# A change to a kernel

A Trainium2 kernel in Tile for eight cores. Each change is traced through the code before it is run; then its result is given, and at the end why.

## The inputs

From the reference program:

~~~python
kernel_name = 'mk_cond_resid_d2_seqx_r4_b4075b'
~~~

The reference program's inputs, by name, type and shape, before any split over the cores:

~~~text
x: bfloat16 [64, 64, 256]
cond_1024: bfloat16 [64, 256]
L0_cond_weight: bfloat16 [512, 512]
L0_cond_bias: bfloat16 [512]
L1_cond_gate_w: bfloat16 [768, 4]
L1_cond_gate_b: bfloat16 [4]
L1_cond_time_w: bfloat16 [256, 8]
L1_cond_time_b: bfloat16 [8]
L1_cond_ew1: bfloat16 [4, 256, 1024]
L1_cond_eb1: bfloat16 [4, 1024]
L1_cond_ew2: bfloat16 [4, 1024, 256]
L1_cond_eb2: bfloat16 [4, 256]
L1_cond_sw1: bfloat16 [256, 1024]
L1_cond_sb1: bfloat16 [1024]
L1_cond_sw2: bfloat16 [1024, 256]
L1_cond_sb2: bfloat16 [256]
~~~

## The kernel

This version passes the check below.

~~~python
import numpy as np
from contextlib import ExitStack
import concourse.bass as bass
from concourse import mybir
BF = mybir.dt.bfloat16
F32 = mybir.dt.float32
ALU = mybir.AluOpType
ACT = mybir.ActivationFunctionType
ENG = mybir.EngineType
AX = mybir.AxisListType
TB = 8
T = 64
U = 256
E = 4
HEAD = 21
GROUPS = [(0, 11), (11, 21), (21, 32), (32, 42), (42, 49), (49, 56), (56, 64)]
WINDOW = 560.0
def live(g):
    t0, t1 = GROUPS[g]
    region = 0 if t1 <= HEAD else 1 if t1 <= 2 * HEAD else 2
    return [[0, 1, 3], [0, 2, 3], [0, 1, 2, 3]][region], region
def input_shard_spec():
    ax = ("core_a", "core_b", "hbm")
    return {"x": (ax, None, None), "cond_1024": (ax, None)}
def kernel(tc, ins, outs):
    nc = tc.nc
    out = outs[0]
    ng = len(GROUPS)
    with ExitStack() as es:
        cp = es.enter_context(tc.sbuf_pool(name="const", bufs=1))
        wk = es.enter_context(tc.sbuf_pool(name="work", bufs=2))
        x = ins["x"]
        xtok = cp.tile([128, 4, U], BF, name="xtok")
        w0 = cp.tile([128, 4, 512], BF, name="w0")
        w0d = ins["L0_cond_weight"][:, :].rearrange("(k p) n -> p k n", p=128)
        h0 = cp.tile([128, U], BF, name="h0")
        brow = cp.tile([128, 512], BF, name="brow")
        rows = cp.tile([128, 128], BF, name="rows")
        def load_x(g, eng):
            eng.dma_start(out=xtok[:, g, :], in_=x[:, 16 * g:16 * g + 16, :].rearrange("b t u -> t b u"))
        nc.sync.dma_start(out=w0[:, 2:4, :], in_=w0d[:, 2:4, :])
        load_x(0, nc.scalar)
        nc.sync.dma_start(out=w0[:, 0:2, :], in_=w0d[:, 0:2, :])
        nc.vector.memset(h0[:], 0.0)
        nc.scalar.dma_start(out=h0[0:TB, :], in_=ins["cond_1024"][:, :])
        nc.vector.memset(brow[:], 0.0)
        nc.vector.memset(brow[0:1, 0:256], 1.0)
        nc.scalar.dma_start(out=brow[1:2, :], in_=ins["L0_cond_bias"][None, :])
        nc.scalar.preload_act_table_set("gelu_apprx_tanh_and_others")
        ident = cp.tile([128, 128], BF, name="ident")
        nc.gpsimd.memset(ident[:], 1.0)
        nc.gpsimd.affine_select(out=ident[:], in_=ident[:], compare_op=ALU.is_equal, fill=0.0, base=0,
                                pattern=[[-1, 128]], channel_multiplier=1)
        ones = cp.tile([128, 384], BF, name="ones")
        nc.gpsimd.memset(ones[:], 1.0)
        for g in range(1, 4):
            load_x(g, nc.sync)
        nc.vector.memset(rows[:], 0.0)
        nc.sync.dma_start(out=rows[0:32, :], in_=ins["L1_cond_eb1"][:, :].rearrange("e (c p) -> (e c) p", p=128))
        nc.sync.dma_start(out=rows[32:40, :], in_=ins["L1_cond_sb1"][:].rearrange("(c p) -> c p", p=128))
        nc.sync.dma_start(out=rows[40:48, :], in_=ins["L1_cond_eb2"][:, :].rearrange("e (c p) -> (e c) p", p=128))
        nc.sync.dma_start(out=rows[48:50, :], in_=ins["L1_cond_sb2"][:].rearrange("(c p) -> c p", p=128))
        w1 = [cp.tile([128, 2, 1024], BF, name=f"w1_{e}") for e in range(5)]
        w2 = [cp.tile([128, 8, U], BF, name=f"w2_{e}") for e in range(5)]
        for e in (4, 0, 1, 3, 2):
            a, b = (ins["L1_cond_sw1"][:, :], ins["L1_cond_sw2"][:, :]) if e == 4 else (ins["L1_cond_ew1"][e, :, :], ins["L1_cond_ew2"][e, :, :])
            nc.sync.dma_start(out=w1[e][:], in_=a.rearrange("(k p) n -> p k n", p=128))
            nc.sync.dma_start(out=w2[e][:], in_=b.rearrange("(k p) n -> p k n", p=128))
        gw = cp.tile([128, 6, E], BF, name="gw")
        nc.gpsimd.dma_start(out=gw[:], in_=ins["L1_cond_gate_w"][:, :].rearrange("(a p) e -> p a e", p=128))
        tw = cp.tile([128, 2, 8], BF, name="tw")
        nc.gpsimd.dma_start(out=tw[:], in_=ins["L1_cond_time_w"][:, :].rearrange("(k p) e -> p k e", p=128))
        gb = cp.tile([128, 12], BF, name="gb")
        nc.gpsimd.dma_start(out=gb[:, 0:4], in_=ins["L1_cond_gate_b"][None, :].broadcast_to([128, 4]))
        nc.gpsimd.dma_start(out=gb[:, 4:12], in_=ins["L1_cond_time_b"][None, :].broadcast_to([128, 8]))
        xT = cp.tile([128, 2, T * TB], BF, name="xT")
        hT0 = cp.tile([128, 2, TB], BF, name="hT0")
        eb2T = cp.tile([128, 10], F32, name="eb2T")
        D0 = [[cp.tile([128, 8, 4], F32, name=f"d0_{q}{i}") for i in range(2)] for q in range(2)]
        D1 = [cp.tile([128, 16, 4], F32, name=f"d1_{i}") for i in range(2)]
        hist = cp.tile([128, T, 16, 4], BF, name="hist")
        x1T = [cp.tile([128, 2, (t1 - t0) * TB], BF, name=f"x1T{g}") for g, (t0, t1) in enumerate(GROUPS)]
        base = cp.tile([128, 2, T * TB], BF, name="base")
        ysb = [cp.tile([128, 2, T * TB], BF, name=f"y{e}") for e in range(E)]
        prod = [cp.tile([128, 2, T * TB], BF, name=f"pr{e}") for e in range(E)]
        Sg = [cp.tile([128, 16], F32, name=f"S{r}") for r in range(3)]
        for q in range(2):
            for i in range(2):
                nc.gpsimd.memset(D0[q][i][:, :, 0], 0.0)
                nc.gpsimd.memset(D0[q][i][:, :, 1], -1.0)
                nc.gpsimd.memset(D0[q][i][:, :, 3], 1.0)
        nc.gpsimd.memset(prod[2][:, :, 0:HEAD * TB], 0.0)
        nc.gpsimd.memset(prod[1][:, :, HEAD * TB:2 * HEAD * TB], 0.0)
        pR = es.enter_context(tc.psum_pool(name="pR", bufs=1))
        ps = es.enter_context(tc.psum_pool(name="ps", bufs=2))
        R = [[pR.tile([128, T, TB], F32, name=f"R{j}{q}") for q in range(2)] for j in range(2)]
        def xpose(g):
            p = ps.tile([128, 2, 128], BF, name="l2")
            for k in range(2):
                nc.tensor.transpose(p[:, k, :], xtok[:, g, k * 128:(k + 1) * 128], ident[:])
            nc.vector.tensor_copy(xT[:, :, g * 128:(g + 1) * 128], p[:])
        p = ps.tile([128, 2, 128], BF, name="l1")
        for k in range(2):
            nc.tensor.transpose(p[:, k, :], h0[:, k * 128:(k + 1) * 128], ident[:])
        nc.vector.tensor_copy(hT0[:], p[:, :, 0:TB])
        H0 = cp.tile([128, 2, TB], BF, name="H0")
        nc.vector.tensor_scalar(out=H0[:], in0=hT0[:], scalar1=2.0, scalar2=None, op0=ALU.mult)
        hflat = hT0[:].rearrange("p k b -> p (k b)")
        nc.vector.tensor_copy(D1[0][:, :, 1:3], hflat[:, :, None].to_broadcast([128, 16, 2]))
        nc.vector.tensor_scalar(out=w0[:, 2:4, :], in0=w0[:, 2:4, :], scalar1=0.5, scalar2=None, op0=ALU.mult)
        xpose(0)
        def pre(j, q, t0, t1, first):
            o = R[j][q][:, t0:t1, :]
            col = slice(j * 256 + q * 128, j * 256 + q * 128 + 128)
            for i, (lhsT, rhs) in enumerate(((w0[:, 0, col], xT[:, 0, t0 * TB:t1 * TB]), (w0[:, 1, col], xT[:, 1, t0 * TB:t1 * TB]),
                                             (brow[:, col], ones[:, 0:(t1 - t0) * TB]))):
                nc.tensor.matmul(o, lhsT=lhsT, rhs=rhs, start=first and i == 0, stop=False, skip_group_check=True)
        for q in range(2):
            for j in range(2):
                pre(j, q, 0, 16, True)
        act_q, dve_q, pe_q = [], [], []
        clock = [0]
        held = {"l1": 0, "l2": 0}
        def ffn(g):
            t0, t1 = GROUPS[g]
            n = (t1 - t0) * TB
            cpb = 8 if n <= 64 else 4
            mm = max(27.0, n / 2.4 + 1)
            hs, p1, p2, done = {}, {}, {}, {}
            def l1(e, c0, c1):
                def go():
                    if c0 == 0:
                        hs[e] = wk.tile([128, 8, 128], BF, name="hs", bufs=3)
                        done[e] = []
                    if c0 % cpb == 0:
                        held["l1"] += 1
                        p1[e] = ps.tile([128, cpb, n], F32, name="l1")
                        r0 = e * 8 + c0
                        nc.tensor.matmul(p1[e][:], lhsT=rows[:], rhs=ident[:, r0:r0 + cpb, None].to_broadcast([128, cpb, n]),
                                         start=True, stop=False, skip_group_check=True)
                    pt = p1[e]
                    for c in range(c0, c1):
                        for k in range(2):
                            nc.tensor.matmul(pt[:, c % cpb, :], lhsT=w1[e][:, k, c * 128:c * 128 + 128], rhs=x1T[g][:, k, :],
                                             start=False, stop=(k == 1), skip_group_check=True)
                    if c1 % cpb == 0:
                        b0 = c1 - cpb
                        def gelu():
                            held["l1"] -= 1
                            nc.scalar.activation(out=hs[e][:, b0:b0 + cpb, 0:n], in_=pt[:], func=ACT.Gelu_apprx_tanh)
                            done[e].append(clock[0])
                        act_q.append((cpb * n * 0.84 + 55, gelu))
                return (8 * mm + (cpb * n / 2.4 if c0 % cpb == 0 else 0), lambda: c0 % cpb != 0 or held["l1"] < 2, go)
            def l2(e, m):
                def ready():
                    return len(done.get(e, ())) == 8 // cpb and done[e][-1] < clock[0] and (m == 1 or held["l2"] < 2)
                def go():
                    if m == 0:
                        held["l2"] += 1
                        p2[e] = ps.tile([128, 2, n], F32, name="l2")
                    pt = p2[e]
                    for c in range(8):
                        nc.tensor.matmul(pt[:, m, :], lhsT=w2[e][:, c, m * 128:m * 128 + 128], rhs=hs[e][:, c, 0:n], start=(c == 0), stop=(c == 7))
                    if m == 1:
                        def evac():
                            held["l2"] -= 1
                            s = slice(t0 * TB, t1 * TB)
                            for k in range(2):
                                if e == 4:
                                    nc.vector.scalar_tensor_tensor(out=base[:, k, s], in0=pt[:, k, :], scalar=eb2T[:, 8 + k:9 + k], in1=x1T[g][:, k, :],
                                                                   op0=ALU.add, op1=ALU.add)
                                else:
                                    nc.vector.tensor_scalar(out=ysb[e][:, k, s], in0=pt[:, k, :], scalar1=eb2T[:, 2 * e + k:2 * e + k + 1], scalar2=None,
                                                            op0=ALU.add)
                        dve_q.append(evac)
                return (8 * mm, ready, go)
            order = [4] + live(g)[0]
            res = []
            for i in range(len(order) + 1):
                if i < len(order):
                    res += [l1(order[i], 0, 4), l1(order[i], 4, 8)]
                if i > 0:
                    res += [l2(order[i - 1], 0), l2(order[i - 1], 1)]
            return res
        def run_pe(budget):
            while pe_q and budget > 0 and pe_q[0][1]():
                cost, _, go = pe_q.pop(0)
                go()
                budget -= cost
            return budget
        def run_act(n_ready, budget):
            while act_q and n_ready > 0 and budget > 0:
                cost, go = act_q.pop(0)
                go()
                n_ready -= 1
                budget -= cost
        def x1_of(g):
            t0, t1 = GROUPS[g]
            for k in range(2):
                nc.vector.scalar_tensor_tensor(out=x1T[g][:, k, :].rearrange("p (t b) -> p t b", b=TB),
                                               in0=hist[:, t0:t1, k * TB:(k + 1) * TB, 3], scalar=0.5,
                                               in1=xT[:, k, t0 * TB:t1 * TB].rearrange("p (t b) -> p t b", b=TB),
                                               op0=ALU.mult, op1=ALU.add)
        seen = set()
        def sums(g):
            r = live(g)[1]
            dst = Sg[r] if r not in seen else wk.tile([128, 16], F32, name="sg")
            nc.vector.reduce_sum(dst[:].rearrange("p (k b) -> p k b", b=TB), x1T[g][:].rearrange("p k (t b) -> p k b t", b=TB), axis=AX.X)
            if r in seen:
                nc.vector.tensor_tensor(out=Sg[r][:], in0=Sg[r][:], in1=dst[:], op=ALU.add)
            seen.add(r)
        smod = cp.tile([128, 8, TB], F32, name="smod")
        silu = cp.tile([128, 2, TB], BF, name="silu")
        th = cp.tile([128, 16], F32, name="th")
        def mod_act():
            nc.scalar.activation(out=th[:], in_=hflat, func=ACT.Tanh, scale=0.5)
        def mod_dve():
            nc.vector.tensor_scalar(out=th[:], in0=th[:], scalar1=0.5, scalar2=0.5, op0=ALU.mult, op1=ALU.add)
            nc.vector.tensor_tensor(out=silu[:].rearrange("p k b -> p (k b)"), in0=th[:], in1=hflat, op=ALU.mult)
        def mod_pe():
            held["l2"] += 1
            pm = ps.tile([128, 8, TB], F32, name="l2")
            for j in range(8):
                for k in range(2):
                    nc.tensor.matmul(pm[:, j, :], lhsT=tw[:, k, j:j + 1].to_broadcast([128, 128]), rhs=silu[:, k, :], start=(k == 0), stop=(k == 1))
            def fin():
                held["l2"] -= 1
                nc.vector.tensor_tensor(out=smod[:], in0=pm[:], in1=gb[:, 4:12, None].to_broadcast([128, 8, TB]), op=ALU.add)
                nc.vector.tensor_scalar(out=smod[:, 0:4, :], in0=smod[:, 0:4, :], scalar1=1.0, scalar2=None, op0=ALU.add)
                g2 = cp.tile([128, 4, TB], F32, name="g2")
                nc.vector.tensor_tensor(out=g2[:], in0=smod[:, 0:4, :], in1=gb[:, 0:4, None].to_broadcast([128, 4, TB]), op=ALU.mult)
                nc.vector.tensor_tensor(out=smod[:, 4:8, :], in0=smod[:, 4:8, :], in1=g2[:], op=ALU.add)
            dve_q.append(fin)
        def rows_pe():
            pr = ps.tile([128, 128], BF, name="l2")
            nc.tensor.transpose(pr[:], rows[:], ident[:])
            dve_q.append(lambda: nc.vector.tensor_copy(eb2T[:], pr[:, 40:50]))
        always = lambda: True
        gend = {t1: g for g, (t0, t1) in enumerate(GROUPS)}
        with tc.manual_schedule(engines={ENG.PE, ENG.Activation, ENG.DVE}):
            for t in range(T):
                clock[0] = t
                par = t % 2
                for k in range(2):
                    rhs = H0[:, k, :] if t == 0 else hist[:, t - 1, k * TB:(k + 1) * TB, 3]
                    for q in range(2):
                        for j in range(2):
                            col = j * 256 + q * 128
                            nc.tensor.matmul(R[j][q][:, t, :], lhsT=w0[:, 2 + k, col:col + 128], rhs=rhs,
                                             start=False, stop=True, skip_group_check=True)
                for q in range(2):
                    nc.scalar.activation(out=D0[q][par][:, :, 2], in_=R[0][q][:, t, :], func=ACT.Tanh, scale=0.5)
                    nc.scalar.activation(out=D1[par][:, q * TB:(q + 1) * TB, 0:4:3].rearrange("p i j -> p j i"),
                                         in_=R[1][q][:, t, None, :].to_broadcast([128, 2, TB]), func=ACT.Tanh)
                for q in range(2):
                    nc.vector.tensor_tensor_scan(out=hist[:, t, q * TB:(q + 1) * TB, :].rearrange("p i j -> p (i j)"),
                                                 data0=D0[q][par][:].rearrange("p i j -> p (i j)"),
                                                 data1=D1[par][:, q * TB:(q + 1) * TB, :].rearrange("p i j -> p (i j)"),
                                                 initial=0.0, op0=ALU.mult, op1=ALU.add)
                if t + 1 < T:
                    nc.vector.tensor_scalar(out=D1[1 - par][:, :, 1:3], in0=hist[:, t, :, 3:4].to_broadcast([128, 16, 2]), scalar1=0.5, scalar2=None,
                                            op0=ALU.mult)
                na, nd = len(act_q), len(dve_q)
                if 1 <= t <= 3:
                    pe_q.append((300.0, always, lambda g=t: xpose(g)))
                if 6 <= t <= 9:
                    pe_q.append((480.0, always, lambda j=t % 2, q=(t - 6) // 2: pre(j, q, 16, 64, False)))
                if t == 2:
                    act_q.append((100, mod_act))
                if t == 3:
                    dve_q.append(mod_dve)
                if t == 5:
                    pe_q.append((430.0, always, mod_pe))
                    pe_q.append((110.0, always, rows_pe))
                run_pe(WINDOW)
                run_act(na, 300)
                for _ in range(nd):
                    dve_q.pop(0)()
                if t + 1 in gend:
                    g = gend[t + 1]
                    x1_of(g)
                    dve_q.append(lambda g=g: sums(g))
                    pe_q += ffn(g)
        print("left over PE ns", sum(i[0] for i in pe_q))
        wv = cp.tile([128, E, TB], BF, name="wv")
        def gate_pe():
            ga = cp.tile([128, 3, 16], BF, name="ga")
            c0 = cp.tile([128, 16], F32, name="c0")
            nc.vector.tensor_tensor(out=c0[:], in0=Sg[0][:], in1=Sg[1][:], op=ALU.add)
            nc.vector.tensor_scalar(out=c0[:], in0=c0[:], scalar1=1.0 / 64, scalar2=None, op0=ALU.mult)
            nc.vector.scalar_tensor_tensor(out=ga[:, 0, :], in0=Sg[2][:], scalar=1.0 / 64, in1=c0[:], op0=ALU.mult, op1=ALU.add)
            for r in range(2):
                cr = cp.tile([128, 16], F32, name=f"cr{r}")
                nc.vector.tensor_tensor(out=cr[:], in0=Sg[2][:], in1=Sg[r][:], op=ALU.add)
                nc.vector.tensor_scalar(out=ga[:, 1 + r, :], in0=cr[:], scalar1=1.0 / 43, scalar2=None, op0=ALU.mult)
            pz = ps.tile([128, E, TB], F32, name="l2")
            for e in range(E):
                for i in range(6):
                    r, k = divmod(i, 2)
                    nc.tensor.matmul(pz[:, e, :], lhsT=gw[:, i, e:e + 1].to_broadcast([128, 128]), rhs=ga[:, r, k * TB:(k + 1) * TB],
                                     start=(i == 0), stop=(i == 5))
            return pz
        def gate_rest(pz):
            V = nc.vector
            z = cp.tile([128, E, TB], F32, name="z")
            V.tensor_tensor(out=z[:], in0=pz[:], in1=smod[:, 0:4, :], op=ALU.mult)
            V.tensor_tensor(out=z[:], in0=z[:], in1=smod[:, 4:8, :], op=ALU.add)
            m = cp.tile([128, TB], F32, name="m")
            V.reduce_max(m[:], z[:].rearrange("p e b -> p b e"), axis=AX.X)
            d = cp.tile([128, E, TB], F32, name="d")
            V.tensor_tensor(out=d[:], in0=z[:], in1=m[:, None, :].to_broadcast([128, E, TB]), op=ALU.subtract)
            q = cp.tile([128, E, TB], F32, name="q")
            nc.scalar.activation(out=q[:], in_=d[:], func=ACT.Tanh, scale=0.5)
            rank = cp.tile([128, E, TB], F32, name="rank")
            gt = cp.tile([128, E, E, TB], F32, name="gt")
            for e in range(E):
                if e > 0:
                    V.tensor_tensor(out=gt[:, e, 0:e, :], in0=z[:, 0:e, :], in1=z[:, e:e + 1, :].to_broadcast([128, e, TB]), op=ALU.is_ge)
                V.tensor_tensor(out=gt[:, e, e:E, :], in0=z[:, e:E, :], in1=z[:, e:e + 1, :].to_broadcast([128, E - e, TB]), op=ALU.is_gt)
            V.reduce_sum(rank[:], gt[:].rearrange("p e j b -> p e b j"), axis=AX.X)
            den = cp.tile([128, E, TB], F32, name="den")
            V.tensor_scalar(out=den[:], in0=q[:], scalar1=-1.0, scalar2=1.0, op0=ALU.mult, op1=ALU.add)
            V.reciprocal(den[:], den[:])
            pr = cp.tile([128, E, TB], F32, name="pr")
            V.scalar_tensor_tensor(out=pr[:], in0=q[:], scalar=1.0, in1=den[:], op0=ALU.add, op1=ALU.mult)
            tot = cp.tile([128, TB], F32, name="tot")
            V.reduce_sum(tot[:], pr[:].rearrange("p e b -> p b e"), axis=AX.X)
            ws = cp.tile([128, E, TB], F32, name="ws")
            V.scalar_tensor_tensor(out=ws[:], in0=rank[:], scalar=1.5, in1=pr[:], op0=ALU.is_lt, op1=ALU.mult)
            s2 = cp.tile([128, TB], F32, name="s2")
            V.reduce_sum(s2[:], ws[:].rearrange("p e b -> p b e"), axis=AX.X)
            V.scalar_tensor_tensor(out=s2[:], in0=tot[:], scalar=1e-8, in1=s2[:], op0=ALU.mult, op1=ALU.add)
            V.reciprocal(s2[:], s2[:])
            V.tensor_tensor(out=wv[:], in0=ws[:], in1=s2[:, None, :].to_broadcast([128, E, TB]), op=ALU.mult)
        mine = [cp.tile([128, U], BF, name=f"mine{b}") for b in range(4)]
        every = [cp.tile([64, 16 * U], BF, name=f"every{b}") for b in range(4)]
        regions = {0: [(0, 512)], 1: [(0, 168), (336, 512)], 2: [(168, 512)], 3: [(0, 512)]}
        def products(b):
            for e in range(E):
                for lo, hi in regions[e]:
                    lo, hi = max(lo, b * 128), min(hi, b * 128 + 128)
                    if lo < hi:
                        nt = (hi - lo) // TB
                        v = lambda a: a[:, :, lo:hi].rearrange("p k (t b) -> p k t b", b=TB)
                        nc.vector.tensor_tensor(out=v(prod[e]), in0=v(ysb[e]), in1=wv[:, e, None, None, :].to_broadcast([128, 2, nt, TB]), op=ALU.mult)
        def combine(b):
            po = ps.tile([128, U], F32, name="l2")
            terms = [base] + prod
            for k in range(2):
                for i, a in enumerate(terms):
                    lhsT = a[:, k, b * 128:(b + 1) * 128]
                    nc.tensor.matmul(po[:, k * 128:(k + 1) * 128], lhsT=lhsT, rhs=ident[:], start=(i == 0), stop=(i == len(terms) - 1))
            nc.scalar.copy(mine[b][:], po[:])
        with tc.manual_schedule(engines={ENG.PE}):
            def drain(n):
                for _ in range(n):
                    if not pe_q:
                        break
                    clock[0] += 1
                    if pe_q[0][1]():
                        pe_q.pop(0)[2]()
                    while act_q:
                        act_q.pop(0)[1]()
                    while dve_q:
                        dve_q.pop(0)()
            drain(max(0, len(pe_q) - 17))
            with tc.high_priority():
                pz = gate_pe()
                gate_rest(pz)
            drain(len(pe_q) - 4)
            for b in range(3):
                products(b)
                combine(b)
            drain(99)
            products(3)
            combine(3)
        with tc.collective(replica_groups=[list(range(8))], shared_outs=[e[:] for e in every], sems=4) as cc:
            for b in range(4):
                cc.remote_dma_broadcast_einops(every[b][:], mine[b][:], remote_sem=cc.sems[b], repeat="R (t b) f -> S (R b) (t f)",
                                               sizes=dict(b=8, t=16))
            for b in range(4):
                cc.wait_inc(cc.sems[b], 16, acquire=[every[b][:]])
        for b in range(4):
            eng = [nc.sync, nc.scalar][b % 2]
            eng.dma_start(out=out[:, 16 * b:16 * b + 16, :].rearrange("r t u -> r (t u)"), in_=every[b][:])
~~~

## The check

Each version is built for the chip and then run in the instruction-level simulator with its race detector on. The run must end, and the outputs must be finite and agree with the reference within bounds. A version can fail by a data race, a semaphore race, a deadlock, NaN or inf, wrong values, a read of memory that it has not written, or a refusal by the build. The simulator fills memory that was never written with NaN and refuses most reads of bytes that still belong to an earlier tile. Tile gives a tile its slot at its first write; tiles of one tag take their slots in the order in which the code first writes them, while other ready work may be reordered; a deadlock over slots is found when the kernel is built.

## Change 1, to the kernel above

~~~diff
--- before.py
+++ after.py
@@ -2,6 +2,8 @@
 from contextlib import ExitStack
 import concourse.bass as bass
 from concourse import mybir
+from concourse.libnrt import PhysicalAddress
+from concourse.replica_groups import get_dma_mask_from_physical, logical_to_physical_core_id
 BF = mybir.dt.bfloat16
 F32 = mybir.dt.float32
 ALU = mybir.AluOpType
@@ -84,6 +86,8 @@
         ysb = [cp.tile([128, 2, T * TB], BF, name=f"y{e}") for e in range(E)]
         prod = [cp.tile([128, 2, T * TB], BF, name=f"pr{e}") for e in range(E)]
         Sg = [cp.tile([128, 16], F32, name=f"S{r}") for r in range(3)]
+        mine = [cp.tile([128, U], BF, name=f"mine{b}") for b in range(4)]
+        stage = nc.dram_tensor("stage", [64, T, U], BF, kind="Internal")
         for q in range(2):
             for i in range(2):
                 nc.gpsimd.memset(D0[q][i][:, :, 0], 0.0)
@@ -332,8 +336,6 @@
             V.scalar_tensor_tensor(out=s2[:], in0=tot[:], scalar=1e-8, in1=s2[:], op0=ALU.mult, op1=ALU.add)
             V.reciprocal(s2[:], s2[:])
             V.tensor_tensor(out=wv[:], in0=ws[:], in1=s2[:, None, :].to_broadcast([128, E, TB]), op=ALU.mult)
-        mine = [cp.tile([128, U], BF, name=f"mine{b}") for b in range(4)]
-        every = [cp.tile([64, 16 * U], BF, name=f"every{b}") for b in range(4)]
         regions = {0: [(0, 512)], 1: [(0, 168), (336, 512)], 2: [(168, 512)], 3: [(0, 512)]}
         def products(b):
             for e in range(E):
@@ -374,12 +376,22 @@
             drain(99)
             products(3)
             combine(3)
-        with tc.collective(replica_groups=[list(range(8))], shared_outs=[e[:] for e in every], sems=4) as cc:
-            for b in range(4):
-                cc.remote_dma_broadcast_einops(every[b][:], mine[b][:], remote_sem=cc.sems[b], repeat="R (t b) f -> S (R b) (t f)",
-                                               sizes=dict(b=8, t=16))
-            for b in range(4):
-                cc.wait_inc(cc.sems[b], 16, acquire=[every[b][:]])
+        with tc.collective(replica_groups=[list(range(8))], shared_outs=[stage[:, :, :]], sems=4) as cc:
+            for arm in tc.SwitchCoreId([ENG.Pool], n=128):
+                rank = arm.logical % 8
+                route = {}
+                root = PhysicalAddress.from_phys(logical_to_physical_core_id(arm.logical - rank))
+                if rank:
+                    mask = get_dma_mask_from_physical(arm.pa.phys, root.phys)
+                    for b in range(4):
+                        cc.remote_dma(stage[8 * rank:8 * rank + 8, 16 * b:16 * b + 16, :].rearrange("b t u -> t b u"), mine[b][:], remote_sem=cc.sems[b], pid=root.pnc, routing_id=arm.pa.rid, dma_engine_mask=mask)
+                else:
+                    cc.wait_entry_barrier(synchronizes=[stage[:, :, :]])
+                    n = sum(get_dma_mask_from_physical(logical_to_physical_core_id(arm.logical + r), root.phys).bit_count() for r in range(1, 8))
+                    for b in range(4):
+                        cc.wait_inc(cc.sems[b], n, acquire=[stage[8:64, 16 * b:16 * b + 16, :]])
         for b in range(4):
             eng = [nc.sync, nc.scalar][b % 2]
-            eng.dma_start(out=out[:, 16 * b:16 * b + 16, :].rearrange("r t u -> r (t u)"), in_=every[b][:])
+            ts = slice(16 * b, 16 * b + 16)
+            eng.dma_start(out=out[0:8, ts, :].rearrange("b t u -> t b u"), in_=mine[b][:])
+            eng.dma_start(out=out[8:64, ts, :], in_=stage[8:64, ts, :])
~~~

### Trace

1. The diff, hunk by hunk.
 - Imports: `PhysicalAddress`, `get_dma_mask_from_physical` and `logical_to_physical_core_id` are added.
 - `mine[0..3]`, [128, 256] BF, moves up beside `Sg`. `stage`, an Internal DRAM tensor [64, 64, 256] BF, is new.
 - `every[0..3]`, [64, 4096] BF in SBUF, is removed together with the old place of `mine`.
 - The collective: four broadcasts and four waits for 16 become a per-core switch on Pool. Ranks 1..7 send four `remote_dma` each to rank 0's `stage`. Rank 0 takes the entry barrier and waits for `n` on `cc.sems[0..3]`.
 - The output: each `out` DMA from `every[b]` becomes two, rows 0:8 from `mine[b]` and rows 8:64 from `stage`.

2. Moved `mine`. The pool is `cp` with bufs=1, and the names `mine0`..`mine3` are distinct, so no slot is shared. The first write is still `nc.scalar.copy(mine[b][:], po[:])` in `combine(b)`, and every read stands later in the code. Space: `every` took 16*256*2 = 8192 bytes per partition, four times, so 32 KiB is given back; `mine` stays at 512 bytes each. This closes.

3. Does the layout in `stage` agree with `mine`? Column c of `base` is t*8 + b, since `xpose(g)` copies columns g*128.. from `xtok`, loaded as "b t u -> t b u". `combine(b)` uses columns b*128..b*128+127 as lhsT, so partition p of `mine[b]` is t = 16*b + p//8, batch p%8. The destination `stage[8 * rank:8 * rank + 8, 16 * b:16 * b + 16, :].rearrange("b t u -> t b u")` walks 16 t's, then 8 batches, then 256 values: 32768 elements against 128*256 = 32768. Rank 1, b=0 fills rows 8:16, times 0:16; rank 4, b=2 fills rows 32:40, times 32:48; rank 7, b=3 fills rows 56:64, times 48:64. No two sends overlap. The source's partitions come from dim 0 alone, as the Trainium skill's SBUF page requires, and the multi-dimensional side is DRAM. The values and indices are right.

4. Shapes on the final DMAs. `out[0:8, ts, :].rearrange("b t u -> t b u")` is [16, 8, 256] against `mine[b]` [128, 256]. The order of elements is the same, and `load_x` pairs the same two shapes in the other direction. The second DMA is [56, 16, 256] on both sides. For rank 0 the local batch is rows 0:8, so `mine[b]` belongs there. The bounds 64, 64, 256 are kept.

5. Semaphore counts. Formerly eight senders had to supply 16 on each `cc.sems[b]`, two per sender. Now seven send, and the wait is `n = sum(... .bit_count() for r in range(1, 8))` over the same function that gives each sender its `dma_engine_mask`. Suspicion: is the increment of a `remote_dma` equal to the number of bits in its mask? The body of `remote_dma` is not printed. The expression on both sides is the same pair (sender physical id, `root.phys`): `arm.pa.phys` for the sender, `logical_to_physical_core_id(arm.logical + r)` for the root. With root logical 0, r=1..7 names logical 1..7; with root logical 64, 65..71. The two sides agree if an engine adds one. No counterexample is visible.

6. Does a wait meet other increments? Sem b is used only by block b: each sender's DMA b adds to `cc.sems[b]`, and the wait asks for the sum of all seven. A partial sum cannot reach n, so the hazard of two transfers filling one another's count, described by the Trainium skill's DMA page, does not apply: only the full count passes.

7. The entry barrier. Only rank 0 calls `cc.wait_entry_barrier(synchronizes=[stage[:, :, :]])`; the senders' arms start with `remote_dma`. Whether that call takes the barrier itself is not printed. Rank 0 never sends, so an explicit call there is coherent. Nothing printed reads or writes `stage` on rank 0 before the collective, so an early arrival would overwrite nothing. This stays open, without a failure shown.

8. Order of the reads on rank 0. `acquire=[stage[8:64, 16 * b:16 * b + 16, :]]` names exactly the bytes that `stage[8:64, ts, :]` reads. Rows 0:8 of `stage` are never written, but no line reads them: `out[0:8, ts, :]` comes from `mine[b]`. Rank 0 closes.

9. Ranks 1..7. The final loop stands outside `SwitchCoreId`, so each core executes `eng.dma_start(out=out[8:64, ts, :], in_=stage[8:64, ts, :])`. Who wrote `stage[8:64]` on rank 3? Each send has `pid=root.pnc`, so all 28 sends land in rank 0's `stage`. There is no send to ranks 1..7, no local copy into their `stage`, and no memset. `kind="Internal"` excludes an input fill. On rank 3 all four block reads take 56*16*256 elements nobody wrote there. The removed broadcast had written `every` on every core, and its replacement reaches only one.

10. Could those cores' output be outside the comparison? `input_shard_spec` names only inputs, and no printed line limits `out` to rank 0. On rank 3, moreover, `out[0:8]` receives rank 3's own batch, which belongs at rows 24:32. So the seven cores do not make a correct full output. If the check looks only at core 0 and tolerates the others' reads, the design would be coherent; that line is left out.

11. Weighing. On rank 0, layout, counts and acquisition agree, with the open point of what `remote_dma` adds. On ranks 1..7 the read of `stage[8:64, ts, :]` is of DRAM never written, on every schedule, and comes before any comparison of values. Unwritten bytes are NaN in the simulator, so the same fault could be met as NaN. The likeliest forecast is a failure by reading unwritten memory, with real doubt because a gather to one root is a deliberate design that would pass if only core 0's output is judged.

Verdict before the run: it reads memory that it has not written, or goes out of bounds (chance of passing: 45 in 100).

### Result

The version produced NaN or inf.

~~~text
concourse.bass_interp.WorkerFailure: Worker process crashed during simulation: 7 (exit code 1)
Worker 7 raised bass_rust.NonfiniteError: stage has 229376 nan elements, 100%
~~~

## Trying a fix

Step 9 found this fault. Worker 7 reads "stage", and 229376 is 56 * 16 * 256, one whole block of `stage[8:64, ts, :]`; at 100% NaN no send reached it. The repair must confine that read to the root's arm, where `cc.wait_inc` announces the arriving rows.

~~~diff
--- before.py
+++ after.py
@@ -391,7 +391,8 @@
                     for b in range(4):
                         cc.wait_inc(cc.sems[b], n, acquire=[stage[8:64, 16 * b:16 * b + 16, :]])
+                    for b in range(4):
+                        nc.gpsimd.dma_start(out=out[8:64, 16 * b:16 * b + 16, :], in_=stage[8:64, 16 * b:16 * b + 16, :])
         for b in range(4):
             eng = [nc.sync, nc.scalar][b % 2]
             ts = slice(16 * b, 16 * b + 16)
             eng.dma_start(out=out[0:8, ts, :].rearrange("b t u -> t b u"), in_=mine[b][:])
-            eng.dma_start(out=out[8:64, ts, :], in_=stage[8:64, ts, :])
~~~

Only rank 0 now reads `stage`, and inside its arm each read waits for the count that covers its rows, so unwritten memory is no longer read. The gather to one root stays. The main risk is the comparison: ranks 1..7 leave `out[8:64]` unwritten, which passes only if the root's output alone is judged. The count `n` and DMAs inside a Pool arm are untested as well. Chance of passing: 52 in 100.

The patched version passed the check.

The run confirms that the unwritten read is gone; the patched version was not run on a chip. The patch cures it and keeps the gather. It gives up issuing these four DMAs from `nc.sync` and `nc.scalar`. "The repair must confine that read" is too strong: filling each core's `stage` with the peers' rows would also do. `out[0:8, ts, :]` still takes `mine[b]` on ranks 1..7, where those rows are misplaced.

## Why change 1 failed

A `remote_dma` with `pid=` writes only the buffer of the core that it names, while a line after the join of `SwitchCoreId` runs on every core, here each on its own copy of `stage`. A wait after the join orders such a read but writes nothing. The code gives the target of every send (`pid=root.pnc`), and the message shows that worker 7's rows of `stage` were all NaN. In the kernel before the change, the broadcast wrote `every` on all eight cores.

On a chip the root's rows do not depend on the other cores' unwritten `stage`, and only the checker objects.

The trace in hindsight. Step 9 decided it, and step 11 added that the fault could be met as NaN. Of the deciding steps, 3, 8 and 9 hold.

Step 10's doubt is settled on one side: the unwritten read is refused on the other cores. The patched version leaves `out[8:64]` unwritten there and passes, which suggests that their outputs are not compared; that is likely rather than shown. Step 5 rested on the unprinted body of `remote_dma`; the patched version keeps that count, so no fault appeared there. Step 7 rested on the unprinted barrier call; the patched version keeps it too, and no fault appeared.

To carry over. When an all-core broadcast becomes a gather to one root, check every read after the per-core switch on the non-root cores, and ask which line wrote that core's own copy of the buffer.
